# A change to a kernel

A Trainium2 kernel in Tile. Each change is traced through the code before it is run; then its result is given, and at the end why.

## The inputs

The reference program's inputs, by name, type and shape:

~~~text
L0_attn_hidden_states: float32 [16, 256, 128]
L0_attn_Wq: float32 [128, 128]
L0_attn_Wk: float32 [128, 128]
L0_attn_Wv: float32 [128, 128]
L0_attn_conv_q: float32 [128, 4]
L0_attn_conv_k: float32 [128, 4]
L0_attn_conv_v: float32 [128, 4]
L0_attn_Wb: float32 [4, 128]
L0_attn_Wmix: float32 [4, 128]
L0_attn_norm_w: float32 [32]
L0_attn_Wo: float32 [128, 128]
L0_ffn_Wq: float32 [128, 128]
L0_ffn_bq: float32 [128]
L0_ffn_Wk: float32 [128, 128]
L0_ffn_bk: float32 [128]
L0_ffn_Wv: float32 [128, 128]
L0_ffn_bv: float32 [128]
L0_ffn_Wo: float32 [128, 128]
L0_ffn_bo: float32 [128]
L0_ffn_gW: float32 [128, 8]
L0_ffn_gb: float32 [8]
L0_ffn_W1: float32 [8, 128, 256]
L0_ffn_b1: float32 [8, 256]
L0_ffn_W2: float32 [8, 256, 128]
L0_ffn_b2: float32 [8, 128]
L0_ffn_ln1_g: float32 [128]
L0_ffn_ln1_b: float32 [128]
L0_ffn_ln2_g: float32 [128]
L0_ffn_ln2_b: float32 [128]
L1_attn_w_in: float32 [128, 512]
L1_attn_conv_w: float32 [256, 1, 4]
L1_attn_conv_b: float32 [256]
L1_attn_w_B: float32 [256, 16]
L1_attn_w_C: float32 [16, 256]
L1_attn_w_out: float32 [256, 128]
L1_ffn_Wg: float32 [8, 128]
L1_ffn_W1: float32 [8, 256, 128]
L1_ffn_W2: float32 [8, 128, 256]
L1_ffn_W3: float32 [8, 256, 128]
L2_attn_w1: float32 [128, 128]
L2_attn_w2: float32 [128, 128]
L2_attn_v: float32 [128, 1]
L2_ffn_centroids: float32 [8, 128]
L2_ffn_ln_g: float32 [128]
L2_ffn_ln_b: float32 [128]
L2_ffn_w1: float32 [8, 128, 512]
L2_ffn_b1: float32 [8, 512]
L2_ffn_w2: float32 [8, 512, 128]
L2_ffn_b2: float32 [8, 128]
L3_attn_pos_embed: float32 [4, 256, 128]
L3_attn_W_Q: float32 [16, 128, 64]
L3_attn_b_Q: float32 [16, 64]
L3_attn_W_K: float32 [16, 128, 64]
L3_attn_b_K: float32 [16, 64]
L3_attn_W_V: float32 [16, 128, 64]
L3_attn_b_V: float32 [16, 64]
L3_attn_W_O: float32 [16, 64, 128]
L3_attn_b_O: float32 [128]
L3_ffn_gate_w: float32 [6, 128]
L3_ffn_gate_b: float32 [6]
L3_ffn_ew1: float32 [6, 128, 128]
L3_ffn_ew2: float32 [6, 128, 128]
L3_ffn_ew3: float32 [6, 128, 128]
L3_ffn_fc1: float32 [128, 128]
L3_ffn_fc2: float32 [128, 128]
L3_ffn_fc3: float32 [128, 128]
~~~

## The kernel

This version passes the check below. Parts that the changes do not touch are left out, as marked.

~~~python
from contextlib import ExitStack, contextmanager
import numpy as np
import concourse.bass as bass
import concourse.tile as tile
from concourse import mybir
from concourse.ap import dram_disjoint_views
FP = mybir.dt.float32
FR = mybir.dt.float32r
HP = mybir.dt.float16
I32 = mybir.dt.int32
AF = mybir.ActivationFunctionType
ALU = mybir.AluOpType
AX = mybir.AxisListType
PSUM = bass.MemoryType.PSUM
P = 128
# ... lines 16 to 124 left out
def rsqrt(K, pool, x, n, eps, scale=1.0, tag="rs"):
# ... lines 126 to 138 left out
def load(K, pool, name, shape=None, eng=None, tag=None):
# ... lines 140 to 147 left out
def load_split(K, pool, name, scale=WS, cols=None):
# ... lines 149 to 159 left out
def split(K, pool, t, name, scale=WS, out=None):
    nc = K.nc
    hi, lo = out or tuple(pool.tile(list(t.shape), HP, name=name + n) for n in ("_hi", "_lo"))
    nc.scalar.activation(hi, t, AF.Copy, scale=scale)
    nc.vector.scalar_tensor_tensor(lo, t, scale, hi, ALU.mult, ALU.subtract)
    return hi, lo
def cut(w, s):
    return w[0][:, s], w[1][:, s]
def mm3(K, out, l, r, start=True, stop=True, place=False):
# ... lines 169 to 174 left out
    for m in i if place else ():
        in_place(K, m)
def bank(K, lane=None):
    K.turn += 1
    if lane is None:
        lane = K.lane[K.turn % len(K.lane)]
    return K.ps.tile([P, 512], FP, name=f"ps{lane}", bufs=K.banks[lane])
@contextmanager
def lane(K, *lanes):
    old, K.lane = K.lane, lanes
    yield
    K.lane = old
def lanes(K, es, *n):
    K.ps = es.enter_context(K.tc.tile_pool(name=f"psum{K.turn}", bufs=1, space=PSUM))
    K.banks, K.lane = n, (0, 1)
# ... lines 190 to 194 left out
        st = pool.tile([P, 6], FP, name=tag + "st")
# ... lines 196 to 212 left out
def x_normal(K, out, x, ln, blk, n=0, eng=None):
# ... lines 214 to 220 left out
def ln_rows(K, wk, x, g, b, tag, eng=None):
# ... lines 222 to 227 left out
def transposed_parts(K, pool, x, tag, bufs=None, place=False):
# ... lines 229 to 231 left out
    for j in range(n):
        i = nc.tensor.transpose(ps[:, 128 * j : 128 * j + 128], x[:, j, :], K.ident)
        if place:
            in_place(K, i)
# ... lines 236 to 248 left out
class Dispatch:
    def __init__(self, K, es, E, name):
        nc = K.nc
        self.K, self.E = K, E
        p = es.enter_context(K.tc.tile_pool(name=name, bufs=1))
        self.wk = es.enter_context(K.tc.tile_pool(name=name + "w", bufs=2))
# ... lines 255 to 268 left out
    def scatter(self, rows, idx):
        self.K.nc.gpsimd.indirect_dma_start(
            out=self.views[self.nv], out_offset=bass.IndirectOffsetOnAxis(ap=idx, axis=0), in_=rows, in_offset=None
        )
        self.nv += 1
    def choose(self, L, sel):
        K, wk = self.K, self.wk
# ... lines 276 to 282 left out
        for s in range(2):
            nc.vector.tensor_tensor(eq, L, bc(m8[:, :, s : s + 1]), ALU.is_equal)
            if s:
                nc.vector.tensor_tensor(eq, eq, sel[:, 0], ALU.subtract)
            nc.vector.tensor_tensor(eq, eq, K.iota.unsqueeze(1).to_broadcast([P, 4, 8]), ALU.mult)
            nc.vector.tensor_reduce(ix.rearrange("p n a -> p (n a)"), eq, AX.X, ALU.max)
            nc.vector.tensor_tensor(sel[:, s], eq, bc(ix), ALU.is_equal)
        return m8
    def place(self, blk, sel, rows):
        K, wk, E = self.K, self.wk, self.E
        nc = K.nc
        both = wk.tile([P, 4, E], HP, name="both")
        nc.vector.tensor_tensor(both, sel[:, 0, :, 0:E], sel[:, 1, :, 0:E], ALU.add)
# ... lines 296 to 310 left out
        nc.vector.tensor_tensor(
            pf, sel[:, :, :, 0:E], self.eix.unsqueeze(1).unsqueeze(1).to_broadcast([P, 2, 4, E]), ALU.mult
        )
        nc.vector.tensor_reduce(self.ex[:, :, js], pf, AX.X, ALU.add)
        nc.vector.tensor_tensor(pf, sel[:, :, :, 0:E], base[:, 0:4].unsqueeze(1).to_broadcast([P, 2, 4, E]), ALU.mult)
# ... lines 316 to 322 left out
        K, E = self.K, self.E
# ... lines 324 to 373 left out
    def tile(self, wk, t):
        nc = self.K.nc
        r = nc.sync.value_load(self.tab[0:1, 0, t : t + 1], min_val=0, max_val=self.E * CAP)
        x = wk.tile([P, 2, D], FP, name="mt_x", bufs=3)
        nc.sync.dma_start(x, rows_of(self.XD[bass.ds(r, 256), :]))
        return x
# ... lines 380 to 385 left out
        K = self.K
# ... lines 387 to 401 left out
class Delta:
    CS = 4096.0
    def __init__(self, K, es):
        nc, tc = K.nc, K.tc
        self.K = K
# ... lines 407 to 409 left out
        with tc.tile_pool(name="l0tap", bufs=2) as tp:
            w = load(K, tp, "l0_wqkv")
            for k, (hi, lo) in enumerate(self.taps):
# ... lines 413 to 415 left out
                nc.scalar.activation(hi, c, AF.Copy)
                nc.vector.tensor_tensor(lo, c, hi, ALU.subtract)
        self.wk = es.enter_context(tc.tile_pool(name="l0wk", bufs=1))
# ... lines 419 to 439 left out
    def prepare(self, half, xn, G):
        K, wk = self.K, self.wk
# ... lines 442 to 448 left out
        for i in range(3):
# ... lines 450 to 460 left out
            yield
# ... lines 462 to 470 left out
        yield
# ... lines 472 to 481 left out
        yield
# ... lines 483 to 486 left out
        yield
        for b in range(2):
# ... lines 489 to 499 left out
            yield
# ... lines 501 to 506 left out
            yield
# ... lines 508 to 512 left out
            yield
    def solve(self, G):
        K, wk = self.K, self.wk
# ... lines 516 to 518 left out
        for j in range(1, 31):
# ... lines 520 to 525 left out
            if j % 2 == 0:
                yield
        nc.vector.transpose(G.AT, A)
    def product(self, blocks, eng, rhs):
        K = self.K
# ... lines 531 to 536 left out
    def finish1(self, G, F):
        K, wk = self.K, self.wk
# ... lines 539 to 548 left out
        yield
    def finish2(self, G, F):
        K, wk = self.K, self.wk
# ... lines 552 to 561 left out
        yield
    def finish3(self, G, F):
        K, wk = self.K, self.wk
# ... lines 565 to 574 left out
        yield
# ... lines 576 to 578 left out
        for n in range(1, 7):
# ... lines 580 to 582 left out
            yield
# ... lines 584 to 587 left out
        yield
    def finish5(self, G, F):
        K, wk = self.K, self.wk
# ... lines 591 to 596 left out
        yield
# ... lines 598 to 605 left out
        yield
    def finish6(self, G, F):
        K, wk = self.K, self.wk
# ... lines 609 to 616 left out
        yield
    def begin(self, G, XNT):
        K, wk = self.K, self.wk
# ... lines 620 to 622 left out
        for half in range(2):
# ... lines 624 to 626 left out
            in_place(K, i)
            yield from self.prepare(half, xn, G)
        yield from self.solve(G)
    def finish(self, G):
# ... lines 631 to 634 left out
        for t in range(4 + len(stages) - 1):
            for i in reversed(range(len(stages))):
                if 0 <= t - i < 4:
                    yield from stages[i](G, F[t - i])
    def run(self, XNT):
        G = [Ctx() for _ in range(4)]
        for g in range(4):
            G[g].g = g
            yield from self.begin(G[g], XNT)
            if g:
                yield from self.finish(G[g - 1])
        yield from self.finish(G[3])
def in_place(K, i):
    if K.mark:
        K.tc.add_manual_dep(i.ins, K.mark, K.after, reason="keeps its place beside other work")
class Beside:
    def __init__(self, K, pieces, lane):
        self.K, self.pieces, self.lane, self.n, self.done = K, pieces, lane, 0, False
    def until(self, n):
        while self.n < n and not self.done:
            with lane(self.K, self.lane):
                self.done = next(self.pieces, self) is self
            self.n += 1
class Attn0:
    def __init__(self, K, es, vec):
        nc = K.nc
        self.K = K
        self.vec = vec
        wp = es.enter_context(K.tc.tile_pool(name="l0fw", bufs=1))
        self.wk = es.enter_context(K.tc.tile_pool(name="l0f", bufs=2))
# ... lines 665 to 701 left out
        K, wk = self.K, self.wk
# ... lines 703 to 714 left out
        K = self.K
        C.q = self.wk.tile([P, 4, 512], HP, name="stk")
# ... lines 717 to 719 left out
        K = self.K
# ... lines 721 to 734 left out
        K, wk = self.K, self.wk
# ... lines 736 to 806 left out
    def out(self, b, z, xr):
        K, wk = self.K, self.wk
        nc = K.nc
        for qt in range(2):
            p2 = bank(K)
            nc.tensor.transpose(p2[:, 0:128], z[:, qt], K.ident)
            zT = wk.tile([P, 128], FP, name="zT")
            nc.scalar.activation(zT, p2[:, 0:128], AF.Copy)
            nc.tensor.matmul(p2[:, 128:256], zT, self.o, start=True, stop=True)
            nc.vector.tensor_tensor(xr[:, 2 * b + qt, :], xr[:, 2 * b + qt, :], p2[:, 128:256], ALU.add)
    def run(self, enter, first, done, beside):
        K, wk = self.K, self.wk
# ... lines 819 to 821 left out
        for blk in range(NB):
            C = Ctx()
# ... lines 824 to 841 left out
        for t, _, f, on in sorted(plan, key=lambda e: e[:2]):
            beside(t)
            with lane(K, on):
                f()
    def gates(self, blk, dsp, x1, keep):
        K, wk = self.K, self.wk
# ... lines 848 to 858 left out
        sel = wk.tile([P, 2, 4, 8], FP, name="sel")
        m8 = dsp.choose(L, sel)
# ... lines 861 to 868 left out
        nc.vector.tensor_tensor(ew, sel, E.unsqueeze(1).to_broadcast([P, 2, 4, 8]), ALU.mult)
# ... lines 870 to 873 left out
        dsp.place(blk, sel, x1)
# ... lines 875 to 885 left out
def l0_experts(K, es, dsp, dr):
    nc = K.nc
    wp = es.enter_context(K.tc.tile_pool(name="l0e", bufs=1))
    wk = es.enter_context(K.tc.tile_pool(name="l0ew", bufs=2))
# ... lines 890 to 895 left out
    def enter(t):
        dr.until(n + 4 * t)
# ... lines 898 to 926 left out
def layer0(K, stages):
    nc, tc = K.nc, K.tc
    xd = K.ap["x"]
    XNT = K.nc.dram_tensor("xnt0_d", [NB, P, 1024], HP, kind="Internal").ap()
# ... lines 931 to 933 left out
    with ExitStack() as es:
        lanes(K, es, 3, 2, 0, 1, 1, 1)
        st = es.enter_context(tc.tile_pool(name="l0st", bufs=1))
# ... lines 937 to 943 left out
        with lane(K, 0):
            with ExitStack() as ea:
# ... lines 946 to 967 left out
                at.run(enter, first, done, lambda t: dr.until((t - 10) * 0.9))
            with ExitStack() as ee, lane(K, 0, 1):
# ... lines 970 to 972 left out
        with lane(K, 0):
            for blk in range(NB):
                rows = K.X[:, 4 * blk : 4 * blk + 4, :]
                nc.sync.dma_start(rows, blk_rows(KD, blk))
                dr.until(dr.n + 12)
# ... lines 978 to 980 left out
        dr.until(10000)
# ... lines 982 to 1003 left out
def onehot_slots(K, wk, lo, hi, name="oh"):
# ... lines 1005 to 1007 left out
    nc.vector.tensor_scalar(a, K.slot16, lo, None, ALU.is_ge)
    nc.vector.tensor_scalar(b, K.slot16, hi, None, ALU.is_ge)
    nc.vector.tensor_tensor(a, a, b, ALU.subtract)
    return a
def l1_route(K, st, wk, XNT, mx):
# ... lines 1013 to 1035 left out
    vi = V.bitcast(I32)
    nc.vector.tensor_scalar(key, vi, 31, -(1 << 31), ALU.arith_shift_right, ALU.bitwise_or)
    nc.vector.tensor_tensor(key, key, vi, ALU.bitwise_xor)
    part = st.tile([P, 2, 256], I32, name="part1")
    nc.vector.tensor_scalar(part[:, 0], key, 14, None, ALU.logical_shift_right)
    nc.vector.tensor_scalar(part[:, 1], key, 0x3FFF, None, ALU.bitwise_and)
    kf = st.tile([P, 2, 256], FP, name="keyf")
    nc.vector.tensor_copy(kf[:, 0], part[:, 0])
    nc.vector.tensor_copy(kf[:, 1], part[:, 1])
    def search(v, first, rounds, tag):
        base = st.tile([P, 1], FP, name=tag)
        nc.vector.memset(base, first)
        for r in reversed(range(rounds)):
            d = dig[:, 7 * r : 7 * r + 7]
            ta = wk.tile([P, 3], FP, name="ta")
            nc.vector.scalar_tensor_tensor(ta, base.to_broadcast([P, 3]), -1.0, d[:, 4:7], ALU.mult, ALU.add)
            tv = wk.tile([P, 4], FP, name="tv")
            nc.vector.tensor_scalar(tv, d[:, 0:4], base, None, ALU.add)
            ca = wk.tile([P, 3], FP, name="ca")
            cv = wk.tile([P, 4], FP, name="cv")
            for i in range(3):
                nc.scalar.activation(junk[:, 0], v, AF.Sign, bias=ta[:, i : i + 1], accum_out=ca[:, i : i + 1])
            for i in range(4):
                nc.vector.tensor_scalar(junk[:, 1], v, tv[:, i : i + 1], None, ALU.is_ge, ALU.add, accum_out=cv[:, i : i + 1])
            ps = bank(K)
            nc.tensor.matmul(ps[:, 4:7], K.ones32, c16, start=True, stop=False)
            nc.tensor.matmul(ps[:, 4:7], half, ca, start=False, stop=True)
            K.mark = nc.tensor.matmul(ps[:, 0:4], same, cv, start=True, stop=True).ins.name
            mx.until(mx.n + 1)
            c7 = wk.tile([P, 7], FP, name="c7")
            dg = wk.tile([P, 1], FP, name="dg")
            nc.vector.tensor_scalar(c7, ps[:, 0:7], 511.5, None, ALU.is_ge, ALU.add, accum_out=dg)
            nc.vector.scalar_tensor_tensor(base, dg, 8.0**r, base, ALU.mult, ALU.add)
        return base
    hi = search(kf[:, 0], 0.0, 6, "kh")
    v = st.tile([P, 256], FP, name="keyv")
    nc.vector.tensor_scalar(v, kf[:, 0], hi, None, ALU.is_equal)
    nc.vector.scalar_tensor_tensor(v, kf[:, 1], 1.0, v, ALU.add, ALU.mult)
    nc.vector.tensor_scalar(kf[:, 0], kf[:, 0], hi, 70000.0, ALU.is_gt, ALU.mult)
    nc.vector.tensor_tensor(v, v, kf[:, 0], ALU.add)
    lo = search(v, 1.0, 5, "kl")
    both = st.tile([P, 2], I32, name="khl")
    nc.vector.tensor_copy(both[:, 0:1], hi)
    nc.vector.tensor_scalar(lo, lo, -1.0, None, ALU.add)
    nc.vector.tensor_copy(both[:, 1:2], lo)
    nc.vector.scalar_tensor_tensor(both[:, 0:1], both[:, 0:1], 14, both[:, 1:2], ALU.logical_shift_left, ALU.bitwise_or)
    thr = to_threshold(K, wk, both[:, 0:1], 1)
    c1 = wk.tile([P, 1], FP, name="cnt")
    nc.vector.tensor_scalar(junk[:, 1], V, thr, None, ALU.is_gt, ALU.add, accum_out=c1)
    ps = bank(K)
    nc.tensor.matmul(ps[:, 0:1], same, c1, start=True, stop=True)
    above = ps[:, 0:1]
    tn = st.tile([P, 3], FP, name="tn")
    nc.vector.tensor_copy(tn[:, 0:1], thr)
    nc.vector.tensor_scalar(tn[:, 1:2], above, -1.0, 512.0, ALU.mult, ALU.add)
    nc.vector.tensor_reduce(tn[:, 2:3], V, AX.X, ALU.max)
    ps = bank(K)
    for i in range(3):
        nc.tensor.transpose(ps[:, 128 * i : 128 * i + 128], tn[:, i : i + 1].to_broadcast([P, P]), K.ident)
    R = st.tile([P, 2, E], FP, name="thrp")
    nc.vector.tensor_copy(R, ps[:, 0:256].rearrange("p (i q) -> p i q", q=128)[:, :, 0:E])
    M = st.tile([P, E], FP, name="maxp")
    nc.vector.tensor_reduce(M, ps[:, 256:384].rearrange("p (w e) -> p e w", e=E), AX.X, ALU.max)
    bc = lambda t: t.unsqueeze(2).to_broadcast([P, E, 32])
    eq = st.tile([P, E, 32], FP, name="eq")
    nc.vector.tensor_tensor(eq, S, bc(R[:, 0]), ALU.is_equal)
    sel = st.tile([P, E, 32], FP, name="sel1")
    nc.vector.tensor_tensor(sel, S, bc(R[:, 0]), ALU.is_gt)
    C, _, _ = prefix(K, st, wk, eq, E, "pe")
    nc.vector.tensor_tensor(C, C, bc(R[:, 1]), ALU.is_le)
    nc.vector.tensor_tensor(C, C, eq, ALU.mult)
    nc.vector.tensor_tensor(sel, sel, C, ALU.add)
    C, lo, hi = prefix(K, st, wk, sel, E, "ps")
    idx = st.tile([P, E, 4], I32, name="idx1")
    slots(K, st, wk, C, lo, hi, E, idx, "s1")
    return idx, M
# ... lines 1112 to 1120 stand in the diff
    nc.tensor.matmul(ps[:, 0:E], K.utri, t16, start=True, stop=True)
    lo = st.tile([P, E], FP, name=tag + "lo")
    nc.vector.tensor_copy(lo, ps[:, 0:E])
    nc.vector.tensor_tensor(C, C, lo.unsqueeze(2).to_broadcast([P, E, 32]), ALU.add)
    hi = st.tile([P, E], FP, name=tag + "hi")
    nc.vector.tensor_copy(hi, C[:, :, 31])
    return C, lo, hi
def slots(K, st, wk, C, lo, hi, E, idx, tag):
    nc = K.nc
    R = st.tile([P, E, 33], HP, name=tag + "R")
    nc.vector.tensor_copy(R[:, :, 0:32], C)
    nc.vector.tensor_copy(R[:, :, 32:33], K.pix.unsqueeze(1).to_broadcast([P, E, 1]))
    for e0 in range(0, E, 2):
        ps = bank(K)
        ne = min(2, E - e0)
        es = slice(e0, e0 + ne)
        for e in range(e0, e0 + ne):
            oh = onehot_slots(K, wk, lo[:, e : e + 1], hi[:, e : e + 1])
            for t in range(4):
                c = ((e - e0) * 4 + t) * 33
                nc.tensor.matmul(ps[:, c : c + 33], oh[:, 128 * t : 128 * t + 128], R[:, e], start=True, stop=True)
        cw = ps[:, 0 : 132 * ne].rearrange("p (e t w) -> p e t w", e=ne, t=4)
        le = st.tile([P, ne, 4, 32], FP, name=tag + "le")
        nc.vector.tensor_tensor(le, cw[:, :, :, 0:32], K.slotp.unsqueeze(1).unsqueeze(3).to_broadcast([P, ne, 4, 32]), ALU.is_le)
        n = st.tile([P, ne, 4], FP, name=tag + "n")
        nc.vector.tensor_reduce(n, le, AX.X, ALU.add)
        nc.vector.scalar_tensor_tensor(idx[:, es], cw[:, :, :, 32], 32.0, n, ALU.mult, ALU.add)
def l1_mixer(K, wp, wk, XNT, S):
    nc = K.nc
    wz = load_split(K, wp, "l1_win", cols=slice(256, 512))
    cw = load_row(K, wp, "l1_conv", 1280).rearrange("p (k c) -> p k c", k=5)
    w = wk.tile([P, 256], FP, name="winx", bufs=1)
    nc.sync.dma_start(w, K.ap["l1_win"][:, 0:256])
    tap = []
    for k in range(4):
        t = wk.tile([P, 256], FP, name="wtap")
        nc.gpsimd.tensor_tensor(t, w, cw[:, k], ALU.mult)
        tap.append(split(K, wp, t, f"tap{k}"))
    cb = wp.tile([P, 256], HP, name="cb")
    nc.gpsimd.memset(cb, 0.0)
    nc.gpsimd.tensor_scalar(cb[0:1], cw[0:1, 4], WS, None, ALU.mult)
    nc.gpsimd.tensor_scalar(cb[32:33], cw[32:33, 4], WS, None, ALU.mult)
    t = wk.tile([P, 256], FP, name="wtap")
    nc.gpsimd.tensor_scalar(t[32:33], cw[32:33, 4], WS, None, ALU.mult)
    nc.gpsimd.tensor_tensor(cb[32:33], t[32:33], cb[32:33], ALU.subtract)
    one = wp.tile([P, 512], HP, name="one1")
    nc.gpsimd.memset(one, 1.0)
    wb = load(K, wp, "l1_wb")
    nc.gpsimd.tensor_scalar(wb, wb, 0.05 / WS, None, ALU.mult)
    wc = load(K, wp, "l1_wc")
    wout = load(K, wp, "l1_wout")
    nc.gpsimd.tensor_scalar(wout, wout, 0.5 / WS, None, ALU.mult)
    decay = wp.tile([P, 512], FP, name="decay")
    nc.gpsimd.memset(decay, 0.9)
    for b in range(2):
        nc.gpsimd.memset(decay[:, 256 * b : 256 * b + 1], 0.0)
    yield
    H = []
    for half in range(2):
        xcs = []
        for c in range(4):
            blk = 2 * c + half
            xc = wk.tile([P, 2, 512], FP, name="xc", bufs=4)
            for ch in range(2):
                ps = bank(K)
                cs = slice(128 * ch, 128 * ch + 128)
                in_place(K, nc.tensor.matmul(ps, cb[:, cs], one, start=True, stop=False))
                pv = ps.rearrange("p (b t) -> p b t", b=2)
                for k in (3, 2, 1, 0):
                    xv = XNT[:, :, 512 * blk : 512 * blk + 512].rearrange("p a (b t) -> p a b t", b=2)[:, :, :, : 253 + k]
                    mm3(K, pv[:, :, 3 - k :], cut(tap[k], cs), (xv[:, 0], xv[:, 1]), start=False, stop=(k == 0))
                th = wk.tile([P, 512], FP, name="thm")
                nc.scalar.activation(th, ps, AF.Tanh, scale=0.5 / WS)
                yield
                in_place(K, nc.vector.scalar_tensor_tensor(xc[:, ch], th, 1.0, ps, ALU.add, ALU.mult))
            xcs.append(xc)
# ... lines 1197 to 1205 left out
    for blk in range(NB):
        c, half = blk // 2, blk % 2
        yz = wk.tile([P, 2, 512], FP, name="yz")
        for ch in range(2):
            zp, yp = bank(K), bank(K)
            in_place(K, nc.tensor.matmul(yp, wc[:, 256 * c + 128 * ch : 256 * c + 128 * ch + 128], H[half], start=True, stop=True))
# ... lines 1212 to 1214 left out
            yield
            in_place(K, nc.vector.scalar_tensor_tensor(th, th, 1.0, zp, ALU.add, ALU.mult))
# ... lines 1217 to 1225 left out
    yield
def l1_experts(K, wp, wk, idx, M, XND, YD, mx):
# ... lines 1228 to 1234 left out
    for e in range(8):
        G = wk.tile([P, 4, D], FP, name="G", bufs=3)
        for t in range(4):
            nc.gpsimd.indirect_dma_start(out=G[:, t, :], out_offset=None, in_=XND, in_offset=bass.IndirectOffsetOnAxis(ap=idx[:, e, t : t + 1], axis=0))
# ... lines 1239 to 1251 left out
        for f in range(2):
            h1, h3 = bank(K), bank(K)
            c = 512 * e + 128 * f
            mm3(K, h1, cut(w13, slice(c, c + 128)), parts(xt))
            mm3(K, h3, cut(w13, slice(c + 256, c + 384)), parts(xt))
            th = wk.tile([P, 512], FP, name="th1")
            K.mark = nc.scalar.activation(th, h1, AF.Tanh, scale=0.5 / WS).ins.name
            nc.vector.scalar_tensor_tensor(th, th, 1.0, h1, ALU.add, ALU.mult)
            nc.vector.tensor_tensor(hT[:, f], th, h3, ALU.mult)
            mx.until(mx.n + 1)
        yp = bank(K)
        y = wk.tile([P, 4, D], FP, name="y1")
        new = []
        for t in range(4):
            s = slice(128 * t, 128 * t + 128)
            for f in range(2):
                nc.tensor.matmul(yp[:, s], hT[:, f, s], w2[:, (2 * e + f) * D : (2 * e + f + 1) * D], start=(f == 0), stop=(f == 1))
            nc.vector.tensor_scalar(y[:, t], yp[:, s], ex[:, t : t + 1], None, ALU.mult)
            i = nc.gpsimd.indirect_dma_start(
                out=YD[t], out_offset=bass.IndirectOffsetOnAxis(ap=idx[:, e, t : t + 1], axis=0), in_=y[:, t, :], in_offset=None, compute_op=ALU.add
            )
            for o in last:
                K.tc.add_manual_dep(i.ins, o, K.after, reason="adds to the same rows in turn")
            new.append(i.ins.name)
        last = new
def layer1(K, stages):
    nc, tc = K.nc, K.tc
    XND = nc.dram_tensor("xn1_d", [NT, D], FP, kind="Internal").ap()
    YB = nc.dram_tensor("y1_d", [NT, D], FP, kind="Internal").ap()
    with ExitStack() as es:
        lanes(K, es, 2, 3, 3)
        st = es.enter_context(tc.tile_pool(name="l1st", bufs=1))
        wk = es.enter_context(tc.tile_pool(name="l1wk", bufs=2))
        z = st.tile([P, 512], FP, name="zero1")
        nc.gpsimd.memset(z, 0.0)
        for b in range(NB):
            nc.sync.dma_start(rows_of(YB[512 * b : 512 * b + 512, :]), z.rearrange("p (j d) -> p j d", d=D))
        YD = dram_disjoint_views(YB, 4)
        XNT = st.tile([P, 2, NT], HP, name="XNT1")
        S = nc.dram_tensor("s1_d", [NT, D], FP, kind="Internal").ap()
        for blk in range(NB):
            xb = K.X[:, 4 * blk : 4 * blk + 4, :]
            if blk % 4 == 0:
                ln = x_stats(K, wk, blk)
            xn = wk.tile([P, 4, D], FP, name="xn1")
            x_normal(K, xn, xb, ln, blk, 1)
            nc.sync.dma_start(rows_of(XND[512 * blk : 512 * blk + 512, :]), xn)
            ps = bank(K)
            for j in range(4):
                nc.tensor.transpose(ps[:, 128 * j : 128 * j + 128], xn[:, j, :], K.ident)
            s = slice(512 * blk, 512 * blk + 512)
            nc.scalar.activation(XNT[:, 0, s], ps, AF.Copy)
            nc.vector.tensor_tensor(XNT[:, 1, s], ps, XNT[:, 0, s], ALU.subtract)
        mx = Beside(K, l1_mixer(K, st, wk, XNT, S), 1)
        mx.done = "g1" in stages
        mx.until(6)
        if "s1" not in stages:
            with lane(K, 0):
                idx, M = l1_route(K, st, wk, XNT, mx)
            with lane(K, 0, 2):
                l1_experts(K, st, wk, idx, M, XND, YD, mx)
        mx.until(1000)
        K.mark = None
        for blk in range(NB):
            rows = K.X[:, 4 * blk : 4 * blk + 4, :]
            sb = wk.tile([P, 4, D], FP, name="sb1")
            if "g1" not in stages:
                nc.sync.dma_start(sb, rows_of(S[512 * blk : 512 * blk + 512, :]))
            if "s1" in stages:
                nc.vector.tensor_copy(rows, sb)
                continue
            g = wk.tile([P, 4, D], FP, name="g1", bufs=3)
            nc.sync.dma_start(g, rows_of(YB[512 * blk : 512 * blk + 512, :]))
            silu_half(K, wk, g, g)
            if "g1" in stages:
                nc.vector.tensor_copy(rows, g)
                continue
            nc.vector.tensor_tensor(g, g, sb, ALU.mult)
            nc.gpsimd.tensor_tensor(rows, rows, g, ALU.add)
# ... lines 1331 to 1337 stand in the diff
        si = S.bitcast(I32)
        key = st.tile([P, 8, 32], I32, name="key2")
        nc.vector.tensor_scalar(key, si, 31, -(1 << 31), ALU.arith_shift_right, ALU.bitwise_or)
        nc.vector.tensor_tensor(key, key, si, ALU.bitwise_xor)
        h = st.tile([P, 8, 32], I32, name="half2")
        self.hi = st.tile([P, 8, 32], FP, name="hi2")
        self.lo = st.tile([P, 8, 32], FP, name="lo2")
        nc.vector.tensor_scalar(h, key, 16, None, ALU.logical_shift_right)
        nc.vector.tensor_copy(self.hi, h)
        nc.vector.tensor_scalar(key, key, 0xFFFF, None, ALU.bitwise_and)
        nc.vector.tensor_copy(self.lo, key)
    def search(self, v, first, tag, beside):
        K, wk = self.K, self.wk
        nc = K.nc
        base = wk.tile([P, 1], FP, name=tag)
        nc.vector.memset(base, first)
        for r in range(4):
            ge = wk.tile([P, 15, 32], HP, name="ge")
            nc.vector.scalar_tensor_tensor(
                ge,
                v.unsqueeze(1).to_broadcast([P, 15, 32]),
                base,
                self.dig[:, 15 * r : 15 * r + 15].unsqueeze(2).to_broadcast([P, 15, 32]),
                ALU.subtract,
                ALU.is_ge,
            )
            ps = bank(K)[:, 0:120]
            gv = ge.rearrange("p n (a b) -> p a n b", a=4)
            for a in range(4):
                i = nc.tensor.matmul(ps, K.ones16, gv[:, a], start=(a == 0), stop=(a == 3))
            K.mark = i.ins.name
            if r or tag == "bh":
                beside()
            cnt = wk.tile([P, 15], FP, name="cnt2")
            nc.vector.tensor_reduce(cnt, ps.rearrange("p (n b) -> p n b", b=8), AX.X, ALU.add)
            dg = wk.tile([P, 1], FP, name="dg2")
# ... lines 1374 to 1384 stand in the diff
        else:
            H = self.search(hi, 0.0, "bh", beside)
            v = wk.tile([P, 32], FP, name="v2")
            t = wk.tile([P, 32], FP, name="t2")
            nc.vector.tensor_scalar(t, hi, H, None, ALU.is_equal)
            nc.vector.scalar_tensor_tensor(v, lo, 1.0, t, ALU.add, ALU.mult)
            nc.vector.tensor_scalar(t, hi, H, 70000.0, ALU.is_gt, ALU.mult)
            nc.vector.tensor_tensor(v, v, t, ALU.add)
            L = self.search(v, 1.0, "bl", beside)
            eq = wk.tile([P, 32], FP, name="eq2")
            n = wk.tile([P, 2], HP, name="n2")
            C = wk.tile([P, 32], FP, name="C2")
            nf = wk.tile([P, 1], FP, name="nf2")
            nc.vector.tensor_scalar(eq, v, L, None, ALU.is_equal)
            nc.vector.tensor_scalar(s, v, L, None, ALU.is_gt, ALU.add, accum_out=nf)
            nc.vector.tensor_copy(n[:, 0:1], nf)
            nc.vector.tensor_tensor_scan(C, K.carry[:, 0:32], eq, 0.0, ALU.mult, ALU.add)
            nc.vector.tensor_copy(n[:, 1:2], C[:, 31:32])
            ps = bank(K)
            nc.tensor.matmul(ps[:, 0:1], K.ones16, n[:, 0:1], start=True, stop=False)
            K.mark = nc.tensor.matmul(ps[:, 0:1], K.utri, n[:, 1:2], start=False, stop=True).ins.name
            beside()
            q = wk.tile([P, 1], FP, name="q2")
            nc.vector.tensor_copy(q, ps[:, 0:1])
            nc.vector.scalar_tensor_tensor(C, C, q, self.full, ALU.add, ALU.is_le)
            nc.vector.tensor_tensor(C, C, eq, ALU.mult)
# ... lines 1411 to 1418 stand in the diff
        self.K, self.XN, self.XNT, self.S = K, XN, XNT, S
        wp = es.enter_context(K.tc.tile_pool(name="l2a", bufs=1))
        self.wk = es.enter_context(K.tc.tile_pool(name="l2aw", bufs=2))
        self.w = load_split(K, wp, "l2_w12")
        self.v = load(K, wp, "l2_v")
        self.band = load(K, wp, "band")
        self.sel = load(K, wp, "sel16")
        self.pq = []
        for i in range(2):
            p = wp.tile([P, 2, 272], FP, name=f"PT{i}")
            q = wp.tile([P, 2, 288], FP, name=f"QT{i}")
            nc.gpsimd.memset(p[:, :, 0:7], 0.0)
            nc.gpsimd.memset(p[:, :, 263:], 0.0)
            nc.gpsimd.memset(q[:, :, 0:15], 0.0)
            nc.gpsimd.memset(q[:, :, 271:], 0.0)
            self.pq.append((p, q))
    def project(self, blk, B):
        K = self.K
        B.pq = p, q = self.pq[blk % 2]
        xt = parts(self.XNT, slice(512 * blk, 512 * blk + 512))
        for i, dst in enumerate((q[:, :, 15:271], p[:, :, 7:263])):
            ps = bank(K)
            mm3(K, ps, cut(self.w, slice(128 * i, 128 * i + 128)), xt, place=True)
            K.nc.scalar.activation(dst, ps.rearrange("p (b t) -> p b t", b=2), AF.Copy, scale=1.0 / WS)
        yield
    def run(self):
        B = [Ctx() for _ in range(NB)]
        for t in range(NB + 2):
            todo = [f(t - i, B[t - i]) for i, f in ((2, self.mix), (1, self.scores), (0, self.project)) if 0 <= t - i < NB]
            while todo:
                for g in list(todo):
                    if next(g, self) is self:
                        todo.remove(g)
                    else:
                        yield
    def scores(self, blk, B):
        K, wk = self.K, self.wk
        nc = K.nc
        PT, QT = B.pq
        ss = bank(K)
        for b in range(2):
            p = PT[:, b].rearrange("p (k m) -> p m k", m=16).unsqueeze(3).to_broadcast([P, 16, 17, 16])
            q = QT[:, b]
            win = bass.AP(tensor=q.tensor, offset=q.offset, ap=[q.ap[0], [1, 16], [16, 17], [1, 16]])
            for h in range(2):
                A = wk.tile([P, 8, 17, 16], FP, name="A2", bufs=3)
                ms = slice(8 * h, 8 * h + 8)
                nc.gpsimd.tensor_tensor(A, p[:, ms], win[:, ms], ALU.add)
                nc.scalar.activation(A, A, AF.Tanh)
                Af = A.rearrange("p m k i -> p m (k i)")
                for i in range(2):
                    for c in range(4):
                        m = 8 * h + 2 * c + i
                        o = nc.tensor.matmul(
                            ss[32 * c : 32 * c + 32, 256 * b : 256 * b + 256],
                            self.v[:, 2 * h + i],
                            Af[:, m - 8 * h, 15 - m : 271 - m],
                            start=(h == 0 and i == 0),
                            stop=(h == 1 and i == 1),
                            tile_position=(0, 32 * c),
                        )
                        in_place(K, o)
                yield
        B.sc = wk.tile([P, 512], FP, name="sc2")
        nc.scalar.activation(B.sc, ss, AF.Copy)
    def mix(self, blk, B):
        K, wk = self.K, self.wk
        nc = K.nc
        sc = B.sc
        ps = bank(K)
        for j in range(4):
            in_place(K, nc.tensor.transpose(ps[:, 128 * j : 128 * j + 128], sc[:, 128 * j : 128 * j + 128], K.ident))
        sv = ps.rearrange("p (j c r) -> p j c r", j=4, c=4)[:, :, :, 0:4]
        mx = wk.tile([P, 4], FP, name="mx2")
        nc.vector.tensor_reduce(mx, sv, AX.XY, ALU.max)
        E = wk.tile([P, 4, 4, 4], FP, name="E2")
        nc.vector.tensor_tensor(E, sv, mx.unsqueeze(2).unsqueeze(3).to_broadcast([P, 4, 4, 4]), ALU.subtract)
# ... lines 1496 to 1499 left out
        yield
        ps = bank(K)
        for j in range(4):
            in_place(K, nc.tensor.transpose(ps[0:16, 128 * j : 128 * j + 128], E[:, j].rearrange("p c r -> p (c r)"), K.ident))
        wT = wk.tile([16, 512], FP, name="wT2")
        nc.scalar.activation(wT, ps[0:16, :], AF.Copy)
        yield
        ws = bank(K)
        in_place(K, nc.tensor.matmul(ws, self.sel, wT, start=True, stop=True))
        op = bank(K)
        for b in range(2):
# ... lines 1511 to 1514 left out
            for t in range(2):
                j = 2 * b + t
                for i in range(2):
# ... lines 1518 to 1520 left out
                    in_place(K, o)
            yield
# ... lines 1523 to 1525 left out
class Experts2:
    def __init__(self, K, es, ND, gb, gW):
        nc = K.nc
        self.K, self.ND = K, ND
        wp = es.enter_context(K.tc.tile_pool(name="l2e", bufs=1))
        self.wk = es.enter_context(K.tc.tile_pool(name="l2ew", bufs=2))
# ... lines 1532 to 1537 left out
        self.YD = nc.dram_tensor("y2_d", [NT, D], FP, kind="Internal").ap()
        self.views = dram_disjoint_views(self.YD, 32)
    def weights(self):
        K = self.K
        for c in range(8):
            s = slice(512 * c, 512 * c + 512)
            t = K.wtmp.tile([P, 512], FP, name="wtmp")
            in_place(K, K.nc.sync.dma_start(t, K.ap["l2_w1"][:, s]))
# ... lines 1546 to 1551 left out
            yield
    def run(self, e, idx):
        K, wk = self.K, self.wk
        nc = K.nc
        G = wk.tile([P, 4, D], FP, name="G2")
        for t in range(4):
            nc.gpsimd.indirect_dma_start(out=G[:, t, :], out_offset=None, in_=self.ND, in_offset=bass.IndirectOffsetOnAxis(ap=idx[:, 0, t : t + 1], axis=0))
        xt = transposed_parts(K, wk, G, "xgt2", place=True)
        yield
        hT = [wk.tile([P, 512], FP, name="hT2", bufs=5) for _ in range(4)]
        for f in range(4):
# ... lines 1563 to 1566 left out
            nc.scalar.activation(hT[f], hp, AF.Gelu_apprx_tanh, bias=b1, scale=1.0 / WS)
            yield
        yp = bank(K)
        y = wk.tile([P, 4, D], FP, name="y2")
        for t in range(4):
            s = slice(128 * t, 128 * t + 128)
            for f in range(4):
                in_place(K, nc.tensor.matmul(yp[:, s], hT[f][:, s], self.w2[:, (4 * e + f) * D : (4 * e + f + 1) * D], start=(f == 0), stop=(f == 3)))
            yield
        nc.vector.scalar_tensor_tensor(
            y, yp.rearrange("p (t d) -> p t d", t=4), 0.5, self.b2[:, e * D : (e + 1) * D].unsqueeze(1).to_broadcast([P, 4, D]), ALU.mult, ALU.add
        )
        for t in range(4):
            nc.gpsimd.indirect_dma_start(
                out=self.views[4 * e + t], out_offset=bass.IndirectOffsetOnAxis(ap=idx[:, 0, t : t + 1], axis=0), in_=y[:, t, :], in_offset=None
            )
        yield
def layer2(K, stages):
    nc, tc = K.nc, K.tc
    ND = nc.dram_tensor("nrm2_d", [NT, D], FP, kind="Internal").ap()
    RD = nc.dram_tensor("r2_d", [NTL, P], FP, kind="Internal").ap()
    with ExitStack() as es:
        lanes(K, es, 2, 3, 3)
        st = es.enter_context(tc.tile_pool(name="l2st", bufs=1))
        wk = es.enter_context(tc.tile_pool(name="l2wk", bufs=2))
        XN = st.tile([P, NTL, D], FP, name="XN2")
        XNT = st.tile([P, 2, NT], HP, name="XNT2")
        S = nc.dram_tensor("s2_d", [NT, D], FP, kind="Internal").ap()
        gb = load(K, st, "l2_gb")
        gW = st.tile([P, 1], FP, name="gW2")
        nc.gpsimd.tensor_scalar(gW, gb[:, 0:1], WS, None, ALU.mult)
        K.lane = 0, 2
        R2 = st.tile([P, NTL], FP, name="R2")
        for blk in range(NB):
            js = slice(4 * blk, 4 * blk + 4)
            xb = K.X[:, js, :]
            if blk % 4 == 0:
                r, m, mv = x_stats(K, wk, blk)
                v = wk.tile([P, 16], FP, name="lxw")
                nc.vector.tensor_tensor(v, mv[:, :, 1], r, ALU.mult)
                nc.vector.tensor_tensor(v, v, r, ALU.mult)
                r2 = rsqrt(K, wk, v, 16, 1e-5, tag="ly")
                nc.vector.tensor_copy(R2[:, 4 * blk : 4 * blk + 16], r2)
                rr, mm = (wk.tile([P, 16], FP, name="lx" + n) for n in "ab")
                nc.vector.tensor_tensor(rr, r, r2, ALU.mult)
                nc.vector.tensor_tensor(mm, m, r2, ALU.mult)
            xn = XN[:, js, :]
            x_normal(K, xn, xb, (r, m), blk, 1)
            nm = wk.tile([P, 4, D], FP, name="nm2")
            x_normal(K, nm, xb, (rr, mm), blk, 4, nc.gpsimd)
            nc.sync.dma_start(rows_of(ND[512 * blk : 512 * blk + 512, :]), nm)
            ps = bank(K)
            for j in range(4):
                nc.tensor.transpose(ps[:, 128 * j : 128 * j + 128], xn[:, j, :], K.ident)
            s = slice(512 * blk, 512 * blk + 512)
            nc.scalar.activation(XNT[:, 0, s], ps, AF.Copy)
            nc.vector.tensor_tensor(XNT[:, 1, s], ps, XNT[:, 0, s], ALU.subtract)
        ps = bank(K)[0:NTL, 0:P]
        nc.tensor.transpose(ps, R2, K.ident)
        rT = st.tile([NTL, P], FP, name="R2T")
        nc.scalar.activation(rT, ps, AF.Copy)
        nc.sync.dma_start(RD, rT)
        rw = st.tile([P, 32], FP, name="R2W")
        nc.sync.dma_start(rw, RD.rearrange("j (a w) -> (j a) w", w=32))
        cf = load(K, st, "l2_cen")
        cen = split(K, st, cf, "cen2", gW)
        ps = bank(K)
        nc.tensor.matmul(ps[:, 256:264], gb[:, 1:2].to_broadcast([P, P]), cf, start=True, stop=True)
        cb = st.tile([P, 8], FP, name="cenb")
        nc.scalar.activation(cb, ps[:, 256:264], AF.Copy, scale=WS)
        for w in range(32):
            mm3(K, ps[:, 8 * w : 8 * w + 8], (XNT[:, 0, w::32], XNT[:, 1, w::32]), cen)
        S8 = st.tile([P, 8, 32], FP, name="s82")
        nc.vector.tensor_tensor(S8, ps[:, 0:256].rearrange("p (w e) -> p e w", e=8), rw.unsqueeze(1).to_broadcast([P, 8, 32]), ALU.mult)
        nc.vector.tensor_tensor(S8, S8, cb.unsqueeze(2).to_broadcast([P, 8, 32]), ALU.add)
        at = Local(K, es, XN, XNT, S)
# ... lines 1643 to 1649 stand in the diff
                bal = Balanced(K, st, wk, S8)
                idx = [st.tile([P, 1, 4], I32, name=f"idx2_{e}") for e in range(8)]
# ... lines 1652 to 1657 stand in the diff
                C.n, C.e = 0, 0
# ... lines 1659 to 1669 stand in the diff
            js = slice(4 * blk, 4 * blk + 4)
            rows = K.X[:, js, :]
            sb = wk.tile([P, 4, D], FP, name="sb2")
            if "g2" not in stages:
                nc.sync.dma_start(sb, rows_of(S[512 * blk : 512 * blk + 512, :]))
            if "s2" in stages:
                nc.vector.tensor_copy(rows, sb)
                continue
            g = wk.tile([P, 4, D], FP, name="g2")
            nc.sync.dma_start(g, rows_of(ex.YD[512 * blk : 512 * blk + 512, :]))
            nc.vector.scalar_tensor_tensor(g, XN[:, js], 0.5, g, ALU.mult, ALU.add)
            silu_half(K, wk, g, g)
            if "g2" in stages:
                nc.vector.tensor_copy(rows, g)
                continue
            nc.vector.tensor_tensor(g, g, sb, ALU.mult)
            nc.gpsimd.tensor_tensor(rows, rows, g, ALU.add)
class Heads:
    def __init__(self, K, es, SD):
        nc = K.nc
        self.K, self.SD = K, SD
        wp = es.enter_context(K.tc.tile_pool(name="l3a", bufs=1))
        self.wk = es.enter_context(K.tc.tile_pool(name="l3aw", bufs=2))
        self.wq, self.wk_, self.wv = (load_split(K, wp, "l3_w" + n) for n in "qkv")
        self.b = load(K, wp, "l3_bqk")
        nc.gpsimd.tensor_scalar(self.b, self.b, WS, None, ALU.mult)
        bv = load(K, wp, "l3_bv")
        self.wo = load(K, wp, "l3_wo")
        bo = load_row(K, wp, "l3_bo", D)
        ps = bank(K)
        for c in range(8):
            nc.tensor.matmul(ps[:, 0:D], bv[:, c : c + 1].to_broadcast([P, P]), self.wo[:, c * D : (c + 1) * D], start=(c == 0), stop=(c == 7))
        self.bo = wp.tile([P, D], FP, name="l3_bo_t")
        nc.vector.tensor_tensor(self.bo, ps[:, 0:D], bo, ALU.add)
        up = load(K, wp, "up")
        self.up = wp.tile([P, P], HP, name="up16")
        nc.gpsimd.tensor_copy(self.up, up)
        self.big = wp.tile([P, P], HP, name="big16")
        nc.gpsimd.tensor_scalar(self.big, K.ident, 60000.0, None, ALU.mult)
        sp = load(K, wp, "spread")
        self.spread = wp.tile([P, 2, P], HP, name="spread16")
        nc.gpsimd.tensor_copy(self.spread.rearrange("p i q -> p (i q)"), sp)
        self.kpad = []
        for i in range(4):
            t = wp.tile([P, 2, 2, 2, 256], HP, name=f"kp{i}")
            nc.gpsimd.memset(t, 0.0)
            self.kpad.append(t)
        self.rz = []
        for i in range(3):
            t = wp.tile([P, 2, P], FP, name=f"rz3_{i}")
            nc.gpsimd.memset(t, 0.0)
            self.rz.append(t)
        self.n = 0
    def keys(self, c, xn):
        K, wk = self.K, self.wk
        nc = K.nc
        s = slice(128 * c, 128 * c + 128)
        q, k = (wk.tile([P, 2, 512], HP, name=n + "3", bufs=4 if n == "q" else 2) for n in "qk")
        for t, w, b in ((q, self.wq, self.b[:, c : c + 1]), (k, self.wk_, self.b[:, 8 + c : 9 + c])):
            ps = bank(K)
            mm3(K, ps, cut(w, s), parts(xn))
            nc.scalar.activation(t[:, 0], ps, AF.Identity, bias=b)
            nc.vector.scalar_tensor_tensor(t[:, 1], ps, b, t[:, 0], ALU.add, ALU.subtract)
        kp = self.kpad[self.n % 4]
        self.n += 1
        for h in range(2):
            r = slice(64 * h, 64 * h + 64)
            nc.sync.dma_start(kp[r, :, h].rearrange("p a b t -> p a (b t)"), k[r])
        return q, kp
    def values(self, xn, b):
        K, wk = self.K, self.wk
        V = wk.tile([P, 2, 1024], FP, name="V3")
        for kt in range(2):
            s = slice(256 * b + 128 * kt, 256 * b + 128 * kt + 128)
            for i in range(2):
                ps = bank(K)
# ... lines 1746 to 1749 left out
        K, wk = self.K, self.wk
# ... lines 1751 to 1772 left out
        K, wk = self.K, self.wk
# ... lines 1774 to 1787 left out
        K, wk = self.K, self.wk
# ... lines 1789 to 1819 left out
        K, wk = self.K, self.wk
# ... lines 1821 to 1829 left out
        K = self.K
# ... lines 1831 to 1861 left out
class Experts3:
    def __init__(self, K, es, dsp, ZD):
        nc = K.nc
        self.K, self.dsp, self.ZD = K, dsp, ZD
        wp = es.enter_context(K.tc.tile_pool(name="l3e", bufs=1))
        self.wk = es.enter_context(K.tc.tile_pool(name="l3ew", bufs=2))
# ... lines 1868 to 1875 left out
    def gates(self, blk, rows, xn):
        K, wk, dsp = self.K, self.wk, self.dsp
# ... lines 1878 to 1891 left out
        sel = wk.tile([P, 2, 4, 8], FP, name="sel3")
        m8 = dsp.choose(L, sel)
# ... lines 1894 to 1898 left out
        dsp.place(blk, sel, rows)
    def shared(self, blk, xn):
        K, wk = self.K, self.wk
# ... lines 1902 to 1914 left out
        K, wk, dsp = self.K, self.wk, self.dsp
# ... lines 1916 to 1933 left out
def layer3(K, stages):
    nc, tc = K.nc, K.tc
    SD = nc.dram_tensor("s3_d", [NT, D], FP, kind="Internal").ap()
    with ExitStack() as es:
        lanes(K, es, 2, 6)
        st = es.enter_context(tc.tile_pool(name="l3st", bufs=1))
        wk = es.enter_context(tc.tile_pool(name="l3wk", bufs=2))
        XNT = st.tile([P, NB, 2, 512], HP, name="XNT3")
# ... lines 1942 to 1945 left out
        with lane(K, 0):
# ... lines 1947 to 1961 left out
        if "g3" not in stages:
            with lane(K, 1):
# ... lines 1964 to 1983 left out
    K = Ctx()
    K.tc, K.nc, K.ap = tc, nc, ap
    with ExitStack() as es:
        cst = es.enter_context(tc.tile_pool(name="cst", bufs=1))
        K.turn = 0
        K.mark = None
        K.after = mybir.DependencyInfo(mybir.DependencyClass.Sync, mybir.DependencyReason.DATA)
        K.wtmp = es.enter_context(tc.tile_pool(name="wtmp", bufs=2))
        def open_x():
            K.X = es.enter_context(tc.tile_pool(name="xp", bufs=1, side="right")).tile([P, NTL, D], FP, name="X")
        K.open_x = open_x
        K.ident = load(K, cst, "ident")
        K.iota = load(K, cst, "iota")
        K.mtix = load(K, cst, "mtix")
        u = load(K, cst, "utri")
        K.utri = cst.tile([P, P], HP, name="utri16")
        nc.gpsimd.tensor_copy(K.utri, u)
        K.ones16 = cst.tile([P, P], HP, name="ones16")
        nc.gpsimd.memset(K.ones16, 1.0)
        K.ones32 = cst.tile([P, P], FP, name="ones32")
        nc.gpsimd.memset(K.ones32, 1.0)
        K.slot16 = cst.tile([P, 512], HP, name="slot16")
# ... lines 2006 to 2008 left out
        K.slotp = load(K, cst, "slotp")
        K.pix = load(K, cst, "pix")
        K.carry = cst.tile([P, 256], FP, name="carry")
# ... lines 2012 to 2026 left out
def kernel(**inputs):
    import concourse.bacc as bacc
    from concourse.bass_utils import run_bass_kernel_spmd
# ... lines 2030 to 2037 left out
~~~

## The check

Each version is built for the chip and then run in the instruction-level simulator with its race detector on. The run must end, and the outputs must be finite and agree with the reference within bounds. A version can fail by a data race, a semaphore race, a deadlock, NaN or inf, wrong values, a read of memory that it has not written, or a refusal by the build. The simulator fills memory that was never written with NaN and refuses most reads of bytes that still belong to an earlier tile. Tile gives a tile its slot at its first write; tiles of one tag take their slots in the order in which the code first writes them, while other ready work may be reordered; a deadlock over slots is found when the kernel is built.

## Change 1, to the kernel above

~~~diff
--- before.py
+++ after.py
@@ -1112,9 +1112,10 @@
 def prefix(K, st, wk, x, E, tag):
     nc = K.nc
     C = st.tile([P, E, 32], FP, name=tag + "C")
-    nc.vector.tensor_tensor_scan(
+    i = nc.vector.tensor_tensor_scan(
         C.rearrange("p e w -> p (e w)"), K.carry[:, 0 : 32 * E], x.rearrange("p e w -> p (e w)"), 0.0, ALU.mult, ALU.add
     )
+    in_place(K, i)
     t16 = wk.tile([P, E], HP, name=tag + "t")
     nc.vector.tensor_copy(t16, C[:, :, 31])
     ps = bank(K)
@@ -1331,7 +1332,7 @@
 class Balanced:
     def __init__(self, K, st, wk, S):
         nc = K.nc
-        self.K, self.st, self.wk = K, st, wk
+        self.K, self.st, self.wk, self.sel = K, st, wk, {}
         self.dig = load_row(K, st, "dig4", 60)
         self.full = st.tile([P, 32], FP, name="c512")
         nc.gpsimd.memset(self.full, 512.0)
@@ -1374,11 +1375,11 @@
             nc.vector.tensor_scalar(cnt, cnt, 511.5, None, ALU.is_ge, ALU.add, accum_out=dg)
             nc.vector.scalar_tensor_tensor(base, dg, 16.0 ** (3 - r), base, ALU.mult, ALU.add)
         return base
-    def take(self, e, idx, beside):
+    def take(self, e, beside):
         K, wk = self.K, self.wk
         nc = K.nc
         hi, lo = self.hi[:, e], self.lo[:, e]
-        sel = wk.tile([P, 1, 32], FP, name="sel2")
+        self.sel[e] = sel = self.st.tile([P, 1, 32], FP, name=f"sel2_{e}")
         s = sel[:, 0]
         if e == 7:
             nc.vector.tensor_scalar(s, hi, 0.0, None, ALU.is_ge)
@@ -1411,8 +1412,14 @@
             nc.vector.tensor_tensor(s, s, C, ALU.add)
             rest = self.hi[:, e + 1 :]
             nc.vector.scalar_tensor_tensor(rest, sel.to_broadcast([P, 7 - e, 32]), -1e6, rest, ALU.mult, ALU.add)
-        C, lo, hi = prefix(K, wk, wk, sel, 1, "p2")
-        slots(K, wk, wk, C, lo, hi, 1, idx, "s2")
+    def index(self, e, idx):
+        K, wk = self.K, self.wk
+        with lane(K, 0):
+            C, lo, hi = prefix(K, wk, wk, self.sel[e], 1, "p2")
+        yield
+        with lane(K, 0):
+            slots(K, wk, wk, C, lo, hi, 1, idx, "s2")
+        yield
 class Local:
     def __init__(self, K, es, XN, XNT, S):
         nc = K.nc
@@ -1643,7 +1650,7 @@
         ex = Experts2(K, es, ND, gb, gW)
         da = Beside(K, at.run(), 1)
         da.done = "g2" in stages
-        PRE, RA, RX = 4, 1.1, 1.2
+        PRE, RA, RX = 4, 1.1, 1.6
         da.until(PRE)
         if "s2" not in stages:
             with lane(K, 0):
@@ -1652,6 +1659,7 @@
                 def run():
                     yield from ex.weights()
                     for e in range(8):
+                        yield from bal.index(e, idx[e])
                         yield from ex.run(e, idx[e])
                 dx = Beside(K, run(), 2)
                 C = Ctx()
@@ -1659,11 +1667,11 @@
                 def beside():
                     C.n += 1
                     da.until(PRE + RA * C.n)
-                    dx.until(min(8 + 10 * C.e, RX * C.n))
+                    dx.until(min(8 + 12 * C.e, RX * C.n))
                 for e in range(8):
-                    bal.take(e, idx[e], beside)
+                    bal.take(e, beside)
                     C.e = e + 1
-                dx.until(100)
+                dx.until(1000)
         da.until(1000)
         K.mark = None
         for blk in range(NB):
~~~

### Trace

1. The hunks in order.
 - `prefix`: the scan result is kept in `i` and given to `in_place(K, i)`. This touches one Vector instruction and an edge to `K.mark`. The callers are `l1_route` (twice) and layer 2.
 - `Balanced.__init__`: adds the dictionary `self.sel`.
 - `take`: loses its `idx` parameter. Its `sel` moves from `wk` tag `sel2` (bufs 2) to eight `st` tiles `sel2_0` to `sel2_7`, each [P,1,32] fp32, 128 bytes.
 - `index(e, idx)`: a new generator that runs `prefix` and then `slots` under `lane(K, 0)`, tag `ps0`, with two yields.
 - `RX` goes from 1.2 to 1.6. `run` gains `yield from bal.index(e, idx[e])`. The cap goes from `8 + 10 * C.e` to `8 + 12 * C.e`. The final `dx.until` goes from 100 to 1000.

2. The scan edge. `in_place` calls `add_manual_dep(i.ins, K.mark, K.after, ...)` only if `K.mark` is set. Is the marked instruction always earlier?
 - In `l1_route` the mark is the `same` matmul of the last round of `search(v, 1.0, 5, "kl")`. It was traced before both `prefix` calls, and the scan input descends from that search anyway, so the edge adds nothing new.
 - In layer 2, `layer1` left `K.mark = None`. aside, the first marks come from `search` in `take`. The scan is traced inside `beside()`, after the mark.
 - The marked matmul reads only `ge` and `K.ones16` (or `n` and `K.utri`), all written earlier, so no edge points backwards.
 - Whether the scan builder returns an object with `.ins` is not printed. The same file passes a `nc.vector.scalar_tensor_tensor` result to `in_place`, and an added edge alters neither operands nor dtypes.

3. Does `self.sel[e]` exist, and is it final, when `index(e)` reads it? The steps of `run` are counted through `Beside.until`.
 - `weights` yields inside `for c in range(8)`: 8 steps.
 - `index` gives 2. `ex.run` gives 1 after `xt`, 4 in the `f` loop, 4 in the `t` loop and 1 at the end, which is 10. Each expert therefore takes 12.
 - While `take(0)` runs, C.e = 0 and the cap is 8. The eighth `next` stops at the last yield of `weights`, so `bal.index(0, ...)` has not begun and `self.sel[0]` is not touched.
 - With C.e = 1 the cap is 20: steps 9 to 20 are exactly expert 0, ending on its final yield. With C.e = 4 the cap is 56 = 8 + 48, the end of expert 3. With C.e = 6 it is 80, the end of expert 5.
 - The fractional argument 1.6·C.n can overshoot only to its ceiling. The cap is an integer, so `while self.n < n` never passes it.
 - `C.e = e + 1` comes after `bal.take(e, beside)` returns, so the closing `nc.vector.tensor_tensor(s, s, C, ALU.add)` has been traced. The old 10 per expert would only have stopped short of an expert's 12 steps; 12 matches the two new yields.

4. The end. The total is 8 + 8·12 = 104 steps, and the old 100 would have dropped the last four, scatters included. `dx.until(1000)` runs to `done`. Expert 7 writes `sel` in the `e == 7` branch without a search, and its index follows there.

5. Burst size. `beside()` runs in four rounds for `bh`, three for `bl` (the `if r or tag == "bh"` test) and once for the tie count: 8 per take.
 - At C.n = 8, 12.8 is capped to 8. At C.n = 9, 14.4 takes `n` to 15, so seven steps run in one call: prefix, slots, gather and transposes, then four `f` steps.
 - At C.n = 33 with C.e = 4, min(56, 52.8) takes `n` from 44 to 53, nine steps.
 - At C.n = 56 with C.e = 6, 89.6 is capped to 80.

6. Can this burst lock up `ps0`, which has 2 banks? In `search` the tile `ps = bank(K)[:, 0:120]` is written, `beside()` is called, and only then does `tensor_reduce(cnt, ps...)` read it.
 - Call it T1. `prefix` then takes T2, `slots` takes T3, and the next round takes T4.
 - T1 and T2 fill both banks. T3 needs one of them freed.
 - T2's only reader is `nc.vector.tensor_copy(lo, ps[:, 0:E])`. It needs the utri matmul, which needs `t16`, the scan, `self.sel[e]` and the marked matmul of T1. None waits for T3, so T2 frees itself.
 - T1's reader, the `tensor_reduce`, needs only T1's matmuls and a `cnt2` slot, and nothing in `beside()` writes `cnt2`. It too can run while T3 waits, so T1's bank can also come free ahead of T3.
 - T3's readers are `le` and the final `idx` operation, which need T3, `K.slotp` and the `n` reduced from `le`. T4 then follows.
 - The tie-count `ps`, open across `beside()` until `tensor_copy(q, ps[:, 0:1])`, has the same shape. No cycle arises.

7. The lane. `until` sets `K.lane` to `(2,)`, and `index` enters `lane(K, 0)` and leaves it before each `yield`, so it restores `(2,)`. `ex.run` draws from `ps2` and `da` from `ps1`, as before. No generator is suspended with lane 0 installed, and `until` puts back the caller's lane after each step, so the search keeps lane 0.

8. SBUF tags held across the yield in `index`: `p2C`, `p2lo`, `p2hi` in `wk`, bufs 2.
 - Each gets one tile per expert, and their readers are in the following step. The next writer comes with expert e+1, ten steps after.
 - `s2R` may receive its `K.pix` column early, because that copy does not need `C`. It is written in tag order into one of two slots, and its earlier readers do not depend on it.
 - In `take`, `C2`, `n2`, `q2` and `eq2` are different names from `p2C` and `p2t`. The base tiles `bh` and `bl`, live across `beside()`, are not drawn by `index`.

9. Values: does later indexing read something `take` has since changed?
 - `take(e)` lowers `rest = self.hi[:, e + 1 :]` from `sel`, which is still read there. The next take never writes `sel2_e`, since each e has its own bufs=1 tile written only in its own take.
 - `prefix` reads only that tile, `K.carry` and `K.utri`. `slots` reads `K.pix`, `K.slot16` and `K.slotp`. None of these changes.
 - `index` writes `idx[e]` before `ex.run(e, idx[e])` reads it, now from the same generator, in trace order. The gather's offset operand is that tile, so Tile sees the dependency.
 - The scatter views `4 * e + t` and their rows are as before.

10. Engines and PSUM. `prefix` and `slots` issue the same instructions as before with the same shapes and dtypes. A second open `ps0` tile sits in its own bank, so its `start=True` cannot clear bits under the search's counts, which the Trainium skill's PSUM page limits to the bank written. The Vector read of T1 beside TensorE writes into T2 involves different banks, and T3, if it takes T1's bank, waits for that read.

11. Space. `st` grows by 8·128 = 1024 bytes and `wk` gives back 2·128 = 256, a net 768 bytes per partition. The layer total cannot be formed from the printed lines.

12. Weighing. No fault was followed to a failure. The riskiest new access is the read of `self.sel[e]` in `index`, closed by `dx.until(min(8 + 12 * C.e, RX * C.n))` with 12 steps per expert. Next is the third `ps0` tile during an open search count, closed by the copy to `lo`, which depends on nothing later. Leftover doubt lies in SBUF room and the unseen lines. The forecast is that the version passes.

Verdict before the run: it passes the check (chance of passing: 87 in 100).

### Result

The version passed the check.

## Why change 1 passed

A near version produced NaN or inf:

~~~text
NonfiniteError: y2_d has 8832 nan elements, 13.4765625%
~~~

From that version to this one:

~~~diff
--- before.py
+++ after.py
@@ -1672,5 +1672,5 @@
                     bal.take(e, beside)
                     C.e = e + 1
-                dx.until(100)
+                dx.until(1000)
         da.until(1000)
         K.mark = None
~~~

Moving `prefix` and `slots` into `run` makes each expert two steps longer. `weights` yields 8 times. Each expert now yields 2 times in `bal.index` and 10 times in `ex.run`, so the generator has 8 + 8·12 = 104 steps.

Before the closing call, `dx.until(min(8 + 12 * C.e, RX * C.n))` stops at 80 at most, with C.e = 6. The closing call must therefore run the rest. With `dx.until(100)`, step 100 is expert 7's four `yp` matmuls for t = 0. Steps 101 to 103 are its other three t values, and step 104 forms `y` and issues its four scatters.

`y2_d` gets its rows only from these scatters. The near version's message, 8832 nan elements at 13.4765625%, means 65536 elements read, a [512, 128] block, with 69 full rows of 128 unwritten. That is likely expert 7's share of the block. `dx.until(1000)` closes this. In the version before the change 100 was enough, because 8 + 80 is 88.

The other risk is `index` reading `self.sel[e]` too early. The cap 8 + 12·C.e ends exactly on the last step of the last chosen expert, so expert e starts only after `take(e)` has been traced. These rules come from the code; the message confirms the missing rows.

On a chip. No chip run of this version is shown, and a pass in the simulator leaves that open.

The trace in hindsight. The forecast was right. Step 4 decided it: 104 steps, and 100 "would have dropped the last four, scatters included", which the near version's NaN in `y2_d` bears out. Step 3's cap count recounts correctly.

Step 8 is false in "ten steps after": the next `p2C` write is 12 steps after the last one and 11 after the `slots` step, since ten `ex.run` steps lie between. Its conclusion stands. Step 2 is false in "The scan is traced inside `beside()`" for experts 6 and 7: the cap stops at 80, so their scans, at steps 81 and 93, are traced in the closing `dx.until`. The last mark, from the tie count of `take(6)`, is still earlier than both, so no edge points backwards.

The pass settles, for build and simulator, the space doubt of step 11, the return value of the scan in step 2 and the bank reasoning of step 6. No step's verdict rested on a guess; the eight `weights` yields rest on a printed `yield` after left-out lines.

To carry over. When yields are added to a generator driven by step counts, recount its total and compare it with every cap, including the final drain. A drain that is too small silently drops the last scatters.
